# A change to a kernel

A Trainium2 kernel in raw Bass. Each change is traced through the code before it is run; then its result is given, and at the end why.

## The inputs

From the reference program:

~~~python
kernel_name = 'mk_seq_postln_d2_jaxref_r8_4bdee6'
~~~

The reference program's inputs, by name, type and shape:

~~~text
L0_attn_x: float32 [8, 256, 256]
L0_attn_Wq: float32 [16, 128, 256]
L0_attn_Wk: float32 [16, 128, 256]
L0_attn_Wv: float32 [16, 128, 256]
L0_ffn_router_w: float32 [256, 16]
L0_ffn_router_b: float32 [16]
L0_ffn_expert_w: float32 [256, 256]
L0_ffn_expert_b: float32 [256]
L1_attn_W: float32 [512, 256]
L1_attn_b: float32 [512]
L1_ffn_rms_weight: float32 [256]
L1_ffn_router_w: float32 [256, 8]
L1_ffn_w_gate: float32 [8, 256, 128]
L1_ffn_w_up: float32 [8, 256, 128]
L1_ffn_w_down: float32 [8, 128, 256]
L1_ffn_sw_gate: float32 [256, 128]
L1_ffn_sw_up: float32 [256, 128]
L1_ffn_sw_down: float32 [128, 256]
~~~

## The kernel

This version passes the check below. Parts that the changes do not touch are left out, as marked.

~~~python
from contextlib import ExitStack
import concourse.bass as bass
from concourse import mybir
F32 = mybir.dt.float32
BF16 = mybir.dt.bfloat16
I32 = mybir.dt.int32
ACT = mybir.ActivationFunctionType
ALU = mybir.AluOpType
AX = mybir.AxisListType
P = 128
NB, T, C = 8, 256, 256
TT = T // P
NT = NB * TT
HC = 128
# ... lines 15 to 20 left out
NEG = -1.0e30
SCALE = float(HD) ** -0.5
LN_EPS = 1e-5
E0 = 16
TOP = NB * T // E0
BITS = 30
E1, TOP1 = 8, 2
FF = 128
RMS_EPS = 1e-6
# ... lines 30 to 35 stand in the diff
    with ExitStack() as whole:
        def keep(name, shape, dt=F32):
            return whole.enter_context(nc.sbuf_tensor(name, shape, dt))
        m = Kept()
        m.x = keep("x", [P, NT, C])
        m.xT = keep("xT", [P, 2, NB * T])
        m.sg = keep("sg", [P, NT, E0])
        m.ident = keep("ident", [P, P])
        m.half_neg = keep("half_neg", [P, NT])
        m.same = keep("same", [P, NB, E0])
# ... lines 46 to 52 stand in the diff
        m.r1w = keep("r1w", [P, 2, E1])
        m.wg = keep("wg", [P, E1 + 1, 2, FF])
        m.wu = keep("wu", [P, E1 + 1, 2, FF])
        m.wd = keep("wd", [FF, E1 + 1, C])
        attention(nc, m, x_in, Wq, Wk, Wv, r0_w, r0_b, e0_w, e0_b, W1, b1, rms_w, r1_w, w_gate, w_up, w_down,
                  sw_gate, sw_up, sw_down)
        rest_of_layers(nc, m, out)
class Kept:
    pass
def attention(nc, m, x_in, Wq, Wk, Wv, r0_w, r0_b, e0_w, e0_b, W1, b1, rms_w, r1_w, w_gate, w_up, w_down,
              sw_gate, sw_up, sw_down):
    with ExitStack() as ctx:
        x, xT, sg, ident, half_neg = m.x, m.xT, m.sg, m.ident, m.half_neg
        def sb(name, shape, dt=F32):
            return ctx.enter_context(nc.sbuf_tensor(name, shape, dt))
        def psum(name, shape, dt=F32):
            return ctx.enter_context(nc.psum_tensor(name, shape, dt))
        def sem(name):
            return ctx.enter_context(nc.semaphore(name))
        def at_least(eng, s, n):
            if n > 0:
                eng.wait_ge(s, n)
# ... lines 75 to 93 left out
        bst = sb("bst", [P, TT, 6])
        mv = sb("mv", [P, TT, 2])
        rstd = sb("rstd", [P, TT])
        shift = sb("shift", [P, TT])
# ... lines 98 to 105 left out
        ld_w = sem("ld_w")
        ld_x = [sem(f"ld_x{b}") for b in range(NB)]
        consts = sem("consts")
        wT_ps, wT_sb = sem("wT_ps"), sem("wT_sb")
        inT_ps, inT_sb = sem("inT_ps"), sem("inT_sb")
        qkv_ps, part_a, part_r, part_b, parts = sem("qkv_ps"), sem("part_a"), sem("part_r"), sem("part_b"), sem("parts")
        fill_ps, k_sb, q_sb = sem("fill_ps"), sem("k_sb"), sem("q_sb")
        a_ps, a_max = sem("a_ps"), sem("a_max")
        nm_tok, nmT_ps, nmT_sb, nm_rows = sem("nm_tok"), sem("nmT_ps"), sem("nmT_sb"), sem("nm_rows")
        b_ps, b_exp, b_cut, pv_ps, o_sb = sem("b_ps"), sem("b_exp"), sem("b_cut"), sem("pv_ps"), sem("o_sb")
        ot_ps = sem("ot_ps")
        ln_mv, ln_rs, ln_x = sem("ln_mv"), sem("ln_rs"), sem("ln_x")
        xT_ps, xT_sb = sem("xT_ps"), sem("xT_sb")
        lg_ps, lg_in, lg_sub, lg_exp, s_tok = sem("lg_ps"), sem("lg_in"), sem("lg_sub"), sem("lg_exp"), sem("s_tok")
        o_div, added, filled = sem("o_div"), sem("added"), sem("filled")
        dve_c, act_c, pool_c = sem("dve_c"), sem("act_c"), sem("pool_c")
        ld_later, masks = sem("ld_later"), sem("masks")
# ... lines 123 to 136 left out
            return misc[fills[f] % 2][:, :].bitcast(BF16).rearrange("p (a r t) -> p a r t", a=2, r=2)
        block = ctx.enter_context(nc.Block())
        @block.sync
        def _(sp):
            sp.dma_start(x[:, 0:TT, :], x_in[0].rearrange("(n p) c -> p n c", p=P)).then_inc(ld_x[0], 16)
            for i, w in enumerate((Wq, Wk, Wv)):
                sp.dma_start(w_nat[:, i, :], w[:, 0:HD, 0:HC]).then_inc(ld_w, 16)
            sp.dma_start(r0w[:, :, :], r0_w.rearrange("(k p) e -> p k e", p=P)).then_inc(ld_w, 16)
            sp.dma_start(rb0[:, :], r0_b.partition_broadcast(P)).then_inc(ld_w, 16)
# ... lines 146 to 152 stand in the diff
                     (m.r1w[:, :, :], r1_w.rearrange("(k p) e -> p k e", p=P)),
                     (m.wg[:, 0, :, :], sw_gate.rearrange("(k p) f -> p k f", p=P)),
                     (m.wu[:, 0, :, :], sw_up.rearrange("(k p) f -> p k f", p=P)), (m.wd[:, 0, :], sw_down),
                     (m.wg[:, 1:, :, :], w_gate.rearrange("e (k p) f -> p e k f", p=P)),
                     (m.wu[:, 1:, :, :], w_up.rearrange("e (k p) f -> p e k f", p=P)),
                     (m.wd[:, 1:, :], w_down.rearrange("e f c -> f e c"))]
            for dst, src in later:
                sp.dma_start(dst, src, allow_slow_non_contiguous=True).then_inc(ld_later, 16)
            for b in range(NB):
                sp.wait_ge(nmT_sb, b + 1)
# ... lines 163 to 166 left out
            sp.wait_ge(ld_later, 16 * len(later))
        N_LDW = 16 * (3 + 2)
        @block.gpsimd
        def _(pool):
            pool.memset(ident[:, :], 0.0).then_inc(pool_c, 1)
            pool.memset(ident_b[:, :], 0.0).then_inc(pool_c, 1)
            pool.memset(causal[:, :, :], 0.0).then_inc(pool_c, 1)
            pool.memset(half_neg[:, :], -0.5).then_inc(pool_c, 1)
            pool.wait_ge(pool_c, 4)
# ... lines 176 to 180 left out
            pool.memset(m.ones[:, :], 1.0).then_inc(pool_c, 1)
# ... lines 182 to 187 left out
            pool.tensor_copy(m.same[:, 1:, :], m.same[:, 0:1, :].to_broadcast([P, NB - 1, E0])).then_inc(masks, 1)
# ... lines 189 to 191 left out
            def cut(b, u, lo, hi):
                pool.wait_ge(b_exp, 12 * b + 6 * u + hi)
                w = P if lo == 0 else T
                part = probs[:, u, lo:hi, :].rearrange("p c (h t) -> p (c h) t", t=w)[:, :, 0:P]
                pool.affine_select(out=part, in_=part, compare_op=ALU.is_ge, fill=0.0, base=0,
                                   pattern=[[0, 8], [1, P]], channel_multiplier=-1).then_inc(b_cut, 1)
            def add_attn(b):
                for t in range(TT):
                    pool.wait_ge(o_div, TT * b + t + 1)
                    xv = x[:, TT * b + t, 0:HC].rearrange("p (r a d) -> p a r d", a=2, d=HD)
                    pool.tensor_tensor(xv, xv, attn[:, t, :, :, :], ALU.add).then_inc(added, 1)
            def normalise(b):
                pool.wait_ge(ln_mv, b + 1)
                pool.tensor_tensor(rstd[:, :], mv[:, :, 1], half_neg[:, 0:TT], ALU.pow).then_inc(ln_rs, 1)
                pool.wait_ge(ln_rs, 2 * b + 1)
                pool.tensor_tensor(shift[:, :], mv[:, :, 0], rstd[:, :], ALU.mult).then_inc(ln_rs, 1)
                pool.wait_ge(ln_rs, 2 * b + 2)
                for t in range(TT):
                    xv = x[:, TT * b + t, :]
                    pool.tensor_scalar(xv, xv, rstd[:, t:t + 1], shift[:, t:t + 1], ALU.mult, ALU.subtract
                                       ).then_inc(ln_x, 1)
# ... lines 213 to 226 left out
        def _(act):
# ... lines 228 to 236 left out
            def qkv_out(b, t):
                act.wait_ge(qkv_ps, TT * b + t + 1)
                bank = misc[(QKV0 + t) % 2]
# ... lines 240 to 270 left out
            def lg_out(b):
                act.wait_ge(lg_sub, b + 1)
                act.activation(sg[:, TT * b:TT * (b + 1), :], lg[:, :, :], ACT.Exp).then_inc(lg_exp, 1)
# ... lines 274 to 303 left out
        def _(dve):
            ticks = [0]
            def tick(ins):
                ticks[0] += 1
                ins.then_inc(dve_c, 1)
                return ticks[0]
# ... lines 310 to 387 left out
            def statistics(b):
                for t in range(TT):
                    dve.wait_ge(added, TT * b + t + 1)
                    v = tick(dve.bn_stats(bst[:, t, :], x[:, TT * b + t, :]))
                at_least(dve, ln_x, TT * b)
                for t in range(TT):
                    dve.wait_ge(dve_c, v)
                    v = tick(dve.bn_aggr(mv[:, t, :], bst[:, t, :]))
                dve.wait_ge(dve_c, v)
                dve.tensor_scalar(mv[:, :, 1], mv[:, :, 1], LN_EPS, None, ALU.add).then_inc(ln_mv, 1)
# ... lines 398 to 440 left out
        def _(pe):
            pe.wait_ge(consts, N_CONST)
            pe.wait_ge(ld_w, N_LDW)
            for i in range(3):
                mm = pe.transpose(misc[0][:, i * P:(i + 1) * P], w_nat[:, i, :], ident[:, :])
            mm.then_inc(wT_ps, 1)
            pe.wait_ge(wT_sb, 1)
            def scores_a(b, k):
                n = 12 * b + k
                u, c, par, pairs = chunk(k)
                bank = abank[n % 2]
# ... lines 452 to 459 left out
                for j, pair in enumerate(pairs):
                    mm = pe.matmul(bank[:, j * w:(j + 1) * w], qT[:, b % 2, par, pair, t * P:(t + 1) * P],
                                   kT[:, b % 2, pair, 0:w], start=False, stop=True, skip_group_check=True)
                mm.then_inc(a_ps, 1)
            def scores_b(b, k):
                n = 12 * b + k
                u, c, par, pairs = chunk(k)
                bank = bbank[n % 3]
# ... lines 468 to 471 left out
                for j, pair in enumerate(pairs):
                    mm = pe.matmul(bank[:, j * w:(j + 1) * w], kT[:, b % 2, pair, s0:s0 + P],
                                   qT[:, b % 2, par, pair, t0:T], start=True, stop=True)
                mm.then_inc(b_ps, 1)
            def values(b, u):
                pe.wait_ge(b_cut, 4 * b + 2 * u + 2)
                at_least(pe, o_sb, 2 * b + u)
                for par in range(2):
# ... lines 480 to 484 left out
                    for j in range(4):
                        h = 8 * u + 2 * j + par
                        mm = pe.matmul(obank[32 * j:32 * j + 32, par * T + P:(par + 1) * T], vaug[:, b % 3, 1, h, :],
# ... lines 488 to 495 left out
            def nm_rows_T(b):
                free_bank(b + 1, NMT)
                pe.wait_ge(nm_tok, b + 1)
                for t in range(TT):
                    mm = pe.transpose(misc[NMT % 2][:, :].bitcast(BF16)[0:48, t * P:(t + 1) * P],
                                      nm[:, t, :, :, :].rearrange("p a i r -> p (a i r)"), ident_b[:, :])
                mm.then_inc(nmT_ps, 1)
            def o_T(b, t):
# ... lines 504 to 506 left out
                for par in range(2):
                    for u in range(2):
                        g = par * 2 + u
                        mm = pe.transpose(misc[(OT0 + t) % 2][:, g * P:(g + 1) * P],
                                          oT[:, b % 2, u, par, t * P:(t + 1) * P], ident[:, :])
                mm.then_inc(ot_ps, 1)
            def in_tr(b):
                free_bank(b - 1, INT)
                pe.wait_ge(ld_x[b], 16)
                for t in range(TT):
                    mm = pe.transpose(misc[INT % 2][:, t * P:(t + 1) * P], x[:, TT * b + t, 0:HC], ident[:, :])
# ... lines 518 to 523 left out
            def fill(b, f):
# ... lines 525 to 527 left out
                for a in range(2):
                    for r in range(2):
                        for t in range(TT):
                            pair = 2 * f + r
                            mm = pe.transpose(view[:, a, r, t, :],
# ... lines 533 to 535 left out
            def x_T(b):
                free_bank(b + 2, XT)
                pe.wait_ge(ln_x, TT * (b + 1))
                for k in range(2):
                    for t in range(TT):
                        mm = pe.transpose(misc[XT % 2][:, (k * TT + t) * P:(k * TT + t + 1) * P],
                                          x[:, TT * b + t, k * P:(k + 1) * P], ident[:, :])
                mm.then_inc(xT_ps, 1)
            def logits(b):
                free_bank(b + 2, LG)
                pe.wait_ge(xT_sb, b + 1)
                for t in range(TT):
                    for k in range(2):
                        mm = pe.matmul(misc[LG % 2][:, t * E0:(t + 1) * E0],
                                       xT[:, k, (TT * b + t) * P:(TT * b + t + 1) * P], r0w[:, k, :],
                                       start=(k == 0), stop=(k == 1))
                mm.then_inc(lg_ps, 1)
# ... lines 553 to 583 left out
def rest_of_layers(nc, m, out):
    with ExitStack() as ctx:
        x, xT, sg, ident, half_neg = m.x, m.xT, m.sg, m.ident, m.half_neg
        def sb(name, shape, dt=F32):
            return ctx.enter_context(nc.sbuf_tensor(name, shape, dt))
        def psum(name, shape, dt=F32):
            return ctx.enter_context(nc.psum_tensor(name, shape, dt))
        def sem(name):
            return ctx.enter_context(nc.semaphore(name))
        def at_least(eng, s, n):
            if n > 0:
                eng.wait_ge(s, n)
# ... lines 596 to 605 left out
        y0 = sb("y0", [P, NT, C])
        w1T = sb("w1T", [P, 2, 2 * C])
        b1h = sb("b1h", [P, 2])
        gate = sb("gate", [P, 2, NB * T])
        val = sb("val", [P, 2, NB * T])
        hid = sb("hid", [P, 2, NB * T])
        bst = sb("bst2", [P, NT, 6])
        mv = sb("mv2", [P, NT, 2])
        rstd = sb("rstd2", [P, NT])
        shift = sb("shift2", [P, NT])
        sq = sb("sq", [P, C])
        ss = sb("ss", [P, NT])
        rr = sb("rr", [P, NT])
        xr = sb("xr", [P, QT, C])
        hT = sb("hT", [P, 2, NB * T])
        lg1 = sb("lg1", [P, QT, E1])
        red = sb("red", [P, QT])
# ... lines 623 to 639 stand in the diff
                                                  sem("h_ps"), sem("h_add"))
        sq_ok, ms_ok, xr_ok, xr_ps, hT_ok = sem("sq_ok"), sem("ms_ok"), sem("xr_ok"), sem("xr_ps"), sem("hT_ok")
        lg_ps, lg_rd, lg_sub, lg_exp, w_ok = sem("lg1_ps"), sem("lg1_rd"), sem("lg1_sub"), sem("lg1_exp"), sem("w_ok")
# ... lines 643 to 650 stand in the diff
                sp.wait_ge(ln_x[2], QT * (q + 1))
                for h in range(2):
                    sp.dma_start(out[2 * q + h].rearrange("(n p) c -> p n c", p=P),
                                 x[:, QT * q + TT * h:QT * q + TT * (h + 1), :]).then_inc(stored, 16)
# ... lines 655 to 696 stand in the diff
                act.wait_ge(w1_ps, k + 1)
                act.copy(w1T[:, k, :], mm[k][:, :]).then_inc(w1_sb, 1)
            act.mul(b1h[:, :], m.b1[:, 0:2], 0.5).then_inc(act_c, 1)
            for i in range(NT // 2):
                act.wait_ge(y0_ps, i + 1)
                act.copy(y0[:, 2 * i:2 * i + 2, :], mm[i % 4][:, :].rearrange("p (n c) -> p n c", n=2)
                         ).then_inc(y0_sb, 1)
            act.wait_ge(act_c, 1)
            def x2_out(q):
# ... lines 706 to 723 stand in the diff
                for k in range(2):
                    act.wait_ge(xr_ps, 2 * q + k + 1)
                    act.activation(hT[:, k, QN * q:QN * (q + 1)], tr[k][:, :], ACT.Copy,
                                   scale=m.rms[:, k:k + 1]).then_inc(hT_ok, 1)
# ... lines 728 to 746 stand in the diff
            def tick(ins):
                ticks[0] += 1
                ins.then_inc(dve_c, 1)
                return ticks[0]
            dve.wait_ge(pr_ps, 1)
            dve.tensor_copy(prob[:, :, :], tr[0][:, 0:2 * P].rearrange("p (j t) -> p j t", j=2)).then_inc(pr_sb, 1)
            dve.memset(cand[:, :], 1 << (BITS - 1)).then_inc(cand_ok, 1)
            dve.wait_ge(pr_sb, 1)
            for r in range(BITS):
# ... lines 756 to 758 left out
                dve.tensor_scalar(over[:, :, :].rearrange("p j t -> p (j t)"),
                                  prob[:, :, :].rearrange("p j t -> p (j t)"), cand[:, :].bitcast(F32), None,
                                  ALU.is_ge, ALU.add, accum_out=cnt[:, 0:1]).then_inc(counted, 1)
# ... lines 762 to 764 left out
                dve.wait_ge(dve_c, v)
                dve.scalar_tensor_tensor(cand[:, :], flip[:, :], bit >> 1, cand[:, :], ALU.bitwise_xor,
                                         ALU.bitwise_xor).then_inc(cand_ok, 1)
            dve.wait_ge(cand_ok, BITS + 1)
# ... lines 769 to 775 left out
            dve.wait_ge(counted, BITS + 1)
            for j in range(2):
                v = tick(dve.tensor_tensor_scan(nth[:, j, :], m.ones[:, :], tie[:, j, :], 0.0, ALU.mult, ALU.add))
            dve.wait_ge(totals, BITS + 1)
            v = tick(dve.tensor_copy(tot[:, :], tr[1][:, 2:7]))
            dve.wait_ge(dve_c, v)
            v = tick(dve.tensor_scalar(lim[:, 0:1], tot[:, 0:1], -1.0, float(TOP), ALU.mult, ALU.add))
            dve.wait_ge(dve_c, v)
            v = tick(dve.tensor_tensor(lim[:, 1:2], lim[:, 0:1], tot[:, 1:2], ALU.subtract))
            dve.wait_ge(dve_c, v)
            v = tick(dve.tensor_tensor(lim[:, :], lim[:, :], tot[:, 3:5], ALU.subtract))
            dve.wait_ge(dve_c, v)
            for j in range(2):
                v = tick(dve.scalar_tensor_tensor(tie[:, j, :], nth[:, j, :], lim[:, j:j + 1], tie[:, j, :],
                                                  ALU.is_le, ALU.mult))
            dve.wait_ge(dve_c, v)
            v = tick(dve.tensor_tensor(over[:, :, :], over[:, :, :], tie[:, :, :], ALU.add))
            dve.wait_ge(dve_c, v)
            dve.tensor_tensor(over[:, :, :], over[:, :, :], prob[:, :, :], ALU.mult).then_inc(chosen, 1)
            dve.wait_ge(g_ps, 1)
            dve.tensor_reduce(gsum[:, :].rearrange("p (j c) -> p j c", j=2),
                              tr[0][:, 0:2 * P].rearrange("p (j c e) -> p j c e", j=2, e=E0), AX.X, ALU.add
                              ).then_inc(g_sb, 1)
# ... lines 799 to 823 stand in the diff
                                                   ALU.add)
                    w.then_inc(scanned, 1)
            def add_hidden(q):
                for i in range(2):
                    dve.wait_ge(h_ps, 2 * q + i + 1)
                    xv = x[:, QT * q + 2 * i:QT * q + 2 * i + 2, :]
                    dve.tensor_tensor(xv, xv, tr[i][:, :].rearrange("p (n c) -> p n c", n=2), ALU.add
                                      ).then_inc(h_add, 1)
                dve.wait_ge(h_add, 2 * (q + 1))
                statistics(1, q)
            def mean_square(q):
# ... lines 835 to 849 stand in the diff
                v = tick(dve.reciprocal(red[:, :], red[:, :]))
                dve.wait_ge(dve_c, v)
                v = tick(dve.tensor_tensor(p1[:, :, :], p1[:, :, :], red[:, :].unsqueeze(2).to_broadcast(wide),
                                           ALU.mult))
                dve.wait_ge(dve_c, v)
                for n in range(QT):
                    v = tick(dve.max(top[:, n, :], p1[:, n, :]))
                dve.wait_ge(dve_c, v)
                v = tick(dve.tensor_tensor(red[:, :], top[:, :, 0], top[:, :, 1], ALU.add))
                v = tick(dve.memset(top[:, :, TOP1:], -1.0))
                dve.wait_ge(dve_c, v)
                v = tick(dve.reciprocal(red[:, :], red[:, :]))
                wv = w1[:, QT * q:QT * (q + 1), :]
                for n in range(QT):
                    v = tick(dve.match_replace(out=w1[:, QT * q + n, :], in_to_replace=top[:, n, :],
                                               in_values=p1[:, n, :], imm_value=0.0))
# ... lines 866 to 889 stand in the diff
                        dve.wait_ge(dn_ps, 2 * i + t // 2 + 1)
# ... lines 891 to 911 stand in the diff
                w = pe.transpose(tr[0][:, j * P:(j + 1) * P],
                                 sg[:, NB * j:NB * (j + 1), :].rearrange("p c e -> p (c e)"), ident[:, :])
            w.then_inc(pr_ps, 1)
            for k in range(2):
                for d in range(4):
# ... lines 917 to 944 stand in the diff
            pe.wait_ge(chosen, 1)
# ... lines 946 to 986 stand in the diff
                            w = pe.transpose(tr[i][:, (2 * t + k) * P:(2 * t + k + 1) * P],
                                             hid[:, k, n * P:(n + 1) * P], ident[:, :])
# ... lines 989 to 1031 stand in the diff
                        at_least(pe, dn_add, QT * (i - 1) + t + 2)
                    w = pe.matmul(dn[t // 2][:, (t % 2) * C:(t % 2 + 1) * C], act_in[:, i % 2, t * P:(t + 1) * P],
# ... lines 1034 to 1044 stand in the diff
def kernel(**inputs):
    import numpy as np
    import concourse.bacc as bacc
    from concourse.bass_utils import run_bass_kernel_spmd
    nc = bacc.Bacc("TRN2", target_bir_lowering=False, num_devices=1)
    arrays, args = {}, []
    for name in INPUTS:
        a = np.ascontiguousarray(inputs[name])
        arrays[f"in_{name}"] = a
        args.append(nc.dram_tensor(f"in_{name}", a.shape, mybir.dt.from_np(a.dtype), kind="ExternalInput").ap())
# ... lines 1055 to 1057 left out
~~~

## The check

Each version is built for the chip and then run in the instruction-level simulator with its race detector on. The run must end, and the outputs must be finite and agree with the reference within bounds. A version can fail by a data race, a semaphore race, a deadlock, NaN or inf, wrong values, a read of memory that it has not written, or a refusal by the build. The simulator fills memory that was never written with NaN and refuses most reads of bytes that still belong to an earlier tile. The race detector takes semaphore waits and drains, with what follows from them, as order. Queue order serves between TensorE's matmuls and transposes, except in the row-tile case below; on another engine it does not order a compute instruction's write after an earlier compute instruction's read, whatever the distance. It also counts as data races, when nothing orders them, two engines on one PSUM bank and 32-partition quadrant, reads included; two matmuls from different row tiles of one tiling mode into one bank and quadrant; and two Pool instructions in which different Q7 cores both read or both write the same 16 partitions, the cores being counted from each operand's start partition. A wait on an engine's compute instruction covers its earlier compute instructions. Most reads of SBUF or PSUM bytes last written under another tensor's name are refused, padding included.

## Change 1, to the kernel above

~~~diff
--- before.py
+++ after.py
@@ -30,6 +30,8 @@
 Q = 4
 QT = NT // Q
 QN = QT * P
+BEGIN = (0, 1, 2, 16)
+FIRST_EXPERT = 12
 MISC = 12
 def program(nc, x_in, Wq, Wk, Wv, r0_w, r0_b, e0_w, e0_b, W1, b1, rms_w, r1_w, w_gate, w_up, w_down,
             sw_gate, sw_up, sw_down, out):
@@ -46,7 +48,7 @@
         m.before = keep("before", [P, NB, E0])
         m.ones = keep("ones", [P, P])
         m.e0w = keep("e0w", [P, 2, C])
-        m.e0b = keep("e0b", [1, C])
+        m.e0b = keep("e0b", [P, C])
         m.w1_nat = keep("w1_nat", [P, 4, C])
         m.b1 = keep("b1s", [P, 4])
         m.rms = keep("rms", [P, 2])
@@ -146,7 +148,7 @@
             for b in range(1, NB):
                 sp.dma_start(x[:, TT * b:TT * (b + 1), :],
                              x_in[b].rearrange("(n p) c -> p n c", p=P)).then_inc(ld_x[b], 16)
-            later = [(m.e0w[:, :, :], e0_w.rearrange("(k p) c -> p k c", p=P)), (m.e0b[:, :], e0_b.unsqueeze(0)),
+            later = [(m.e0w[:, :, :], e0_w.rearrange("(k p) c -> p k c", p=P)), (m.e0b[:, :], e0_b.partition_broadcast(P)),
                      (m.w1_nat[:, :, :], W1.rearrange("(n p) c -> p n c", p=P)),
                      (m.b1[:, :], b1.rearrange("(n p) -> p n", p=P)),
                      (m.rms[:, :], rms_w.rearrange("(k p) -> p k", p=P)),
@@ -623,17 +625,20 @@
         p1 = sb("p1", [P, QT, E1])
         top = sb("top", [P, QT, E1])
         w1 = sb("w1", [P, NT, E1])
-        sil = sb("sil", [P, 2, QN])
+        half = sb("half", [P, 2, QN])
         act_in = sb("act_in", [P, 2, QN])
         tr = [psum(f"tr{i}", [P, 512]) for i in range(2)]
         mm = [psum(f"mm{i}", [P, 512]) for i in range(4)]
+        zb, gb, ub = mm[0:2], mm[2], mm[3]
         dn = [psum(f"dn{i}", [P, 512]) for i in range(2)]
+        y0_ok = sem("y0_ok")
         pr_ps, pr_sb, w1_ps, w1_sb = sem("pr_ps"), sem("pr_sb"), sem("w1_ps"), sem("w1_sb")
         cand_ok, counted, totals = sem("cand_ok"), sem("counted"), sem("totals")
         y0_ps, y0_sb = sem("y0_ps"), sem("y0_sb")
         chosen, g_ps, g_sb = sem("chosen"), sem("g_ps"), sem("g_sb")
         ln_mv = [sem(f"ln{i}_mv") for i in range(3)]
-        ln_rs = sem("ln_rs2")
+        ln_rs = [sem(f"ln{i}_rs") for i in range(3)]
+        rr_ok = sem("rr_ok")
         ln_x = [sem(f"ln{i}_x") for i in range(3)]
         x2_ps, x2_sb = sem("x2_ps"), sem("x2_sb")
         z_ps, z_sb, g_ok, scanned, h_ps, h_add = (sem("z_ps"), sem("z_sb"), sem("g_ok"), sem("scanned"),
@@ -643,8 +648,51 @@
         gu_ps, sil_ok, act_ok, dn_ps, dn_add = sem("gu_ps"), sem("sil_ok"), sem("act_ok"), sem("dn_ps"), sem("dn_add")
         dve_c, act_c, pool_c = sem("dve_c2"), sem("act_c2"), sem("pool_c2")
         stored = sem("stored")
+        mul_ok = sem("mul_ok")
         EX = E1 + 1
+        (ADD, NORM, TURN, LIN0, LIN1, SCAN, HID, NORM1, RMS, TURN1, ROUTE0, ROUTE1) = range(12)
+        STAGES = 12
+        steps = []
+        for t in range(FIRST_EXPERT + Q * EX + 1):
+            stages = [(t - b, q) for q, b in enumerate(BEGIN) if 0 <= t - b < STAGES]
+            steps.append((t - FIRST_EXPERT, stages))
+        tr_uses = []
+        for _, stages in steps:
+            for g, q in stages:
+                if g in (TURN, HID, TURN1, ROUTE0):
+                    tr_uses.append((g, q))
+        tr_read = {TURN: x2_sb, HID: h_add, TURN1: hT_ok}
         block = ctx.enter_context(nc.Block())
+        def tr_free(pe, g, q, i):
+            k = tr_uses.index((g, q))
+            if k == 0:
+                return pe.wait_ge(g_sb, 1)
+            before = tr_uses[:k] if i == 0 else [u for u in tr_uses[:k] if u[0] != ROUTE0]
+            if not before:
+                return pe.wait_ge(g_sb, 1)
+            pg, pq = before[-1]
+            if pg == ROUTE0:
+                pe.wait_ge(lg_sub, pq + 1)
+            else:
+                pe.wait_ge(tr_read[pg], 2 * pq + i + 1)
+        def follow(emit_stage, emit_expert):
+            for i, stages in steps:
+                if 0 <= i <= Q * EX:
+                    emit_expert(i, lambda: [emit_stage(g, q) for g, q in stages])
+                else:
+                    for g, q in stages:
+                        emit_stage(g, q)
+        def normalise(eng, i, q, tiles):
+            eng.wait_ge(ln_rs[i], 2 * (q + 1))
+            for n in tiles:
+                n += QT * q
+                if eng is nc.scalar:
+                    w = nc.scalar.activation(x[:, n, :], x[:, n, :], ACT.Identity, bias=shift[:, n:n + 1],
+                                             scale=rstd[:, n:n + 1])
+                else:
+                    w = eng.tensor_scalar(x[:, n, :], x[:, n, :], rstd[:, n:n + 1], shift[:, n:n + 1], ALU.mult,
+                                          ALU.add)
+                w.then_inc(ln_x[i], 1)
         @block.sync
         def _(sp):
             for q in range(Q):
@@ -655,42 +703,42 @@
             sp.wait_ge(stored, 16 * NB)
         @block.gpsimd
         def _(pool):
-            rs = [0]
-            def normalise(i, q):
+            for i in range(NT // 2):
+                pool.wait_ge(y0_sb, i + 1)
+                yv = y0[:, 2 * i:2 * i + 2, :]
+                pool.tensor_tensor(yv, yv, m.e0b[:, :].unsqueeze(1).to_broadcast([P, 2, C]), ALU.add
+                                   ).then_inc(y0_ok, 1)
+            def scales(i, q):
                 n0, n1 = QT * q, QT * (q + 1)
                 pool.wait_ge(ln_mv[i], q + 1)
-                pool.tensor_tensor(rstd[:, n0:n1], mv[:, n0:n1, 1], half_neg[:, 0:QT], ALU.pow).then_inc(ln_rs, 1)
-                pool.wait_ge(ln_rs, rs[0] + 1)
-                pool.tensor_tensor(shift[:, n0:n1], mv[:, n0:n1, 0], rstd[:, n0:n1], ALU.mult).then_inc(ln_rs, 1)
-                pool.wait_ge(ln_rs, rs[0] + 2)
-                rs[0] += 2
-                for n in range(n0, n1):
-                    pool.tensor_scalar(x[:, n, :], x[:, n, :], rstd[:, n:n + 1], shift[:, n:n + 1], ALU.mult,
-                                       ALU.subtract).then_inc(ln_x[i], 1)
-            def sigmoid(q):
-                for k in range(2):
-                    pool.wait_ge(z_sb, 4 * q + k + 1)
-                    gv = gate[:, k, QN * q:QN * (q + 1)]
-                    pool.tensor_scalar(gv, gv, 0.5, 0.5, ALU.mult, ALU.add).then_inc(g_ok, 1)
+                if i > 0:
+                    pool.wait_ge(ln_x[i - 1], n1)
+                pool.tensor_tensor(rstd[:, n0:n1], mv[:, n0:n1, 1], half_neg[:, 0:QT], ALU.pow
+                                   ).then_inc(ln_rs[i], 1)
+                pool.wait_ge(ln_rs[i], 2 * q + 1)
+                pool.tensor_tensor(shift[:, n0:n1], mv[:, n0:n1, 0], rstd[:, n0:n1], ALU.mult).then_inc(ln_rs[i], 1)
+            def sigmoid(q, k):
+                pool.wait_ge(z_sb, 4 * q + 2 * k + 1)
+                gv = gate[:, k, QN * q:QN * (q + 1)]
+                pool.tensor_scalar(gv, gv, 0.5, 0.5, ALU.mult, ALU.add).then_inc(g_ok, 1)
             def over_rms(q):
                 n0, n1 = QT * q, QT * (q + 1)
                 pool.wait_ge(ms_ok, q + 1)
-                pool.tensor_tensor(rr[:, n0:n1], ss[:, n0:n1], half_neg[:, 0:QT], ALU.pow).then_inc(pool_c, 1)
-                pool.wait_ge(pool_c, q + 1)
-                at_least(pool, xr_ps, 2 * q)
-                for n in range(n0, n1):
-                    pool.tensor_scalar(xr[:, n - n0, :], x[:, n, :], rr[:, n:n + 1], None, ALU.mult
-                                       ).then_inc(xr_ok, 1)
-            for s in range(Q + 2):
-                if s < Q:
-                    normalise(0, s)
-                    sigmoid(s)
-                if 0 <= s - 1 < Q:
-                    normalise(1, s - 1)
-                if 0 <= s - 2 < Q:
-                    over_rms(s - 2)
-            for q in range(Q):
-                normalise(2, q)
+                pool.tensor_tensor(rr[:, n0:n1], ss[:, n0:n1], half_neg[:, 0:QT], ALU.pow).then_inc(rr_ok, 1)
+            def stage(g, q):
+                if g == ADD:
+                    scales(0, q)
+                elif g in (LIN0, LIN1):
+                    sigmoid(q, g - LIN0)
+                elif g == HID:
+                    scales(1, q)
+                elif g == RMS:
+                    over_rms(q)
+            def expert(i, side):
+                if i > 0 and i % EX == 0:
+                    scales(2, i // EX - 1)
+                side()
+            follow(stage, expert)
         @block.scalar
         def _(act):
             for k in range(2):
@@ -706,18 +754,16 @@
                 for k in range(2):
                     act.wait_ge(x2_ps, 2 * q + k + 1)
                     act.copy(xT[:, k, QN * q:QN * (q + 1)], tr[k][:, :]).then_inc(x2_sb, 1)
-            def squash(q):
-                for d in range(4):
-                    act.wait_ge(z_ps, 4 * q + d + 1)
-                    if d < 2:
-                        act.activation(gate[:, d, QN * q:QN * (q + 1)], mm[d][:, :], ACT.Tanh, bias=b1h[:, d:d + 1],
-                                       scale=0.5).then_inc(z_sb, 1)
-                    else:
-                        act.activation(val[:, d - 2, QN * q:QN * (q + 1)], mm[d][:, :], ACT.Tanh,
-                                       bias=m.b1[:, d:d + 1]).then_inc(z_sb, 1)
+            def squash(q, k):
+                act.wait_ge(z_ps, 4 * q + 2 * k + 1)
+                act.activation(gate[:, k, QN * q:QN * (q + 1)], zb[0][:, :], ACT.Tanh, bias=b1h[:, k:k + 1],
+                               scale=0.5).then_inc(z_sb, 1)
+                act.wait_ge(z_ps, 4 * q + 2 * k + 2)
+                act.activation(val[:, k, QN * q:QN * (q + 1)], zb[1][:, :], ACT.Tanh,
+                               bias=m.b1[:, 2 + k:3 + k]).then_inc(z_sb, 1)
             def squares(q):
+                act.wait_ge(ln_x[1], QT * (q + 1))
                 for n in range(QT * q, QT * (q + 1)):
-                    act.wait_ge(ln_x[1], n + 1)
                     at_least(act, sq_ok, n)
                     act.activation(sq[:, :], x[:, n, :], ACT.Square, accum_out=ss[:, n:n + 1]).then_inc(sq_ok, 1)
             def hT_out(q):
@@ -728,19 +774,29 @@
             def lg_out(q):
                 act.wait_ge(lg_sub, q + 1)
                 act.activation(p1[:, :, :], lg1[:, :, :], ACT.Exp).then_inc(lg_exp, 1)
-            for s in range(Q + 2):
-                if s < Q:
-                    x2_out(s)
-                    squash(s)
-                if 0 <= s - 1 < Q:
-                    squares(s - 1)
-                if 0 <= s - 2 < Q:
-                    hT_out(s - 2)
-                    lg_out(s - 2)
-            for i in range(Q * EX):
-                act.wait_ge(gu_ps, 2 * i + 1)
-                at_least(act, act_ok, i - 1)
-                act.activation(sil[:, i % 2, :], mm[2 * (i % 2)][:, :], ACT.Silu).then_inc(sil_ok, 1)
+            def stage(g, q):
+                if g == NORM:
+                    normalise(act, 0, q, range(2, QT))
+                elif g == TURN:
+                    x2_out(q)
+                elif g in (LIN0, LIN1):
+                    squash(q, g - LIN0)
+                elif g == NORM1:
+                    normalise(act, 1, q, range(2, QT))
+                    squares(q)
+                elif g == TURN1:
+                    hT_out(q)
+                elif g == ROUTE0:
+                    lg_out(q)
+            def expert(i, side):
+                if i < Q * EX:
+                    act.wait_ge(gu_ps, 2 * i + 1)
+                    at_least(act, act_ok, i - 1)
+                    act.activation(half[:, i % 2, :], gb[:, :], ACT.Tanh, scale=0.5).then_inc(sil_ok, 1)
+                if i > 0 and i % EX == 0:
+                    normalise(act, 2, i // EX - 1, range(2, QT))
+                side()
+            follow(stage, expert)
         @block.vector
         def _(dve):
             ticks = [0]
@@ -799,25 +855,25 @@
             dve.wait_ge(g_sb, 1)
             def statistics(i, q):
                 n0, n1 = QT * q, QT * (q + 1)
-                v = 0
                 for n in range(n0, n1):
                     v = tick(dve.bn_stats(bst[:, n, :], x[:, n, :]))
+                dve.wait_ge(dve_c, v)
                 for n in range(n0, n1):
-                    dve.wait_ge(dve_c, v - (n1 - 1 - n) if n == n0 else v)
-                    w = tick(dve.bn_aggr(mv[:, n, :], bst[:, n, :]))
-                dve.wait_ge(dve_c, w)
+                    v = tick(dve.bn_aggr(mv[:, n, :], bst[:, n, :]))
+                dve.wait_ge(dve_c, v)
+                tick(dve.tensor_scalar(mv[:, n0:n1, 0], mv[:, n0:n1, 0], -1.0, None, ALU.mult))
                 dve.tensor_scalar(mv[:, n0:n1, 1], mv[:, n0:n1, 1], LN_EPS, None, ALU.add).then_inc(ln_mv[i], 1)
             def add_experts(q):
-                dve.wait_ge(y0_sb, QT // 2 * (q + 1))
+                dve.wait_ge(y0_ok, QT // 2 * (q + 1))
                 for n in range(QT * q, QT * (q + 1)):
                     v = tick(dve.scalar_tensor_tensor(x[:, n, :], y0[:, n, :], gsum[:, n:n + 1], x[:, n, :],
                                                       ALU.mult, ALU.add))
                 dve.wait_ge(dve_c, v)
                 statistics(0, q)
             def recur(q):
-                dve.wait_ge(g_ok, 2 * (q + 1))
-                dve.wait_ge(z_sb, 4 * (q + 1))
                 for k in range(2):
+                    dve.wait_ge(g_ok, 2 * q + k + 1)
+                    dve.wait_ge(z_sb, 4 * q + 2 * k + 2)
                     for h in range(2):
                         at = slice(QN * q + T * h, QN * q + T * (h + 1))
                         w = dve.tensor_tensor_scan(hid[:, k, at], gate[:, k, at], val[:, k, at], 0.0, ALU.mult,
@@ -835,15 +891,22 @@
                 n0, n1 = QT * q, QT * (q + 1)
                 dve.wait_ge(sq_ok, n1)
                 dve.tensor_scalar(ss[:, n0:n1], ss[:, n0:n1], 1.0 / C, RMS_EPS, ALU.mult, ALU.add).then_inc(ms_ok, 1)
-            def route(q):
-                wide = [P, QT, E1]
+            def over_rms(q):
+                dve.wait_ge(rr_ok, q + 1)
+                at_least(dve, xr_ps, 2 * q)
+                for t in range(QT):
+                    n = QT * q + t
+                    dve.tensor_scalar(xr[:, t, :], x[:, n, :], rr[:, n:n + 1], None, ALU.mult).then_inc(xr_ok, 1)
+            wide = [P, QT, E1]
+            def route_in(q):
                 dve.wait_ge(lg_ps, q + 1)
                 at_least(dve, w_ok, q)
-                z = mm[0][:, 0:QT * E1].rearrange("p (n e) -> p n e", e=E1)
+                z = tr[0][:, 0:QT * E1].rearrange("p (n e) -> p n e", e=E1)
                 v = tick(dve.tensor_reduce(red[:, :], z, AX.X, ALU.max))
                 dve.wait_ge(dve_c, v)
                 dve.tensor_tensor(lg1[:, :, :], z, red[:, :].unsqueeze(2).to_broadcast(wide), ALU.subtract
                                   ).then_inc(lg_sub, 1)
+            def route_out(q):
                 dve.wait_ge(lg_exp, q + 1)
                 v = tick(dve.tensor_reduce(red[:, :], p1[:, :, :], AX.X, ALU.add))
                 dve.wait_ge(dve_c, v)
@@ -866,24 +929,39 @@
                 dve.wait_ge(dve_c, v)
                 v = tick(dve.tensor_tensor(wv, p1[:, :, :], wv, ALU.subtract))
                 dve.wait_ge(dve_c, v)
-                dve.tensor_tensor(wv, wv, red[:, :].unsqueeze(2).to_broadcast(wide), ALU.mult).then_inc(w_ok, 1)
-            for s in range(Q + 2):
-                if s < Q:
-                    add_experts(s)
-                    recur(s)
-                if 0 <= s - 1 < Q:
-                    add_hidden(s - 1)
-                    mean_square(s - 1)
-                if 0 <= s - 2 < Q:
-                    route(s - 2)
+                dve.scalar_tensor_tensor(wv, wv, 0.5, red[:, :].unsqueeze(2).to_broadcast(wide), ALU.mult, ALU.mult
+                                         ).then_inc(w_ok, 1)
+            def stage(g, q):
+                if g == ADD:
+                    add_experts(q)
+                elif g == NORM:
+                    normalise(dve, 0, q, range(2))
+                elif g == SCAN:
+                    recur(q)
+                elif g == HID:
+                    add_hidden(q)
+                elif g == NORM1:
+                    normalise(dve, 1, q, range(2))
+                elif g == RMS:
+                    mean_square(q)
+                elif g == TURN1:
+                    over_rms(q)
+                elif g == ROUTE0:
+                    route_in(q)
+                elif g == ROUTE1:
+                    route_out(q)
             def gated(i):
+                h = half[:, i % 2, :]
                 dve.wait_ge(sil_ok, i + 1)
+                dve.scalar_tensor_tensor(h, h, 1.0, gb[:, :], ALU.add, ALU.mult).then_inc(mul_ok, 1)
                 dve.wait_ge(gu_ps, 2 * (i + 1))
                 at_least(dve, dn_ps, 2 * (i - 1))
-                dve.tensor_tensor(act_in[:, i % 2, :], sil[:, i % 2, :], mm[2 * (i % 2) + 1][:, :], ALU.mult
-                                  ).then_inc(act_ok, 1)
-            def add_down(q, e):
-                i = EX * q + e
+                dve.wait_ge(mul_ok, i + 1)
+                dve.tensor_tensor(act_in[:, i % 2, :], h, ub[:, :], ALU.mult).then_inc(act_ok, 1)
+            def add_down(i):
+                q, e = divmod(i, EX)
+                if e == 1:
+                    dve.wait_ge(w_ok, q + 1)
                 for t in range(QT):
                     n = QT * q + t
                     if t % 2 == 0:
@@ -891,21 +969,20 @@
                     if e > 0:
                         dve.wait_ge(dn_add, QT * (i - 1) + t + 1)
                     d = dn[t // 2][:, (t % 2) * C:(t % 2 + 1) * C]
-                    if e == 0:
-                        w = dve.tensor_tensor(x[:, n, :], x[:, n, :], d, ALU.add)
-                    else:
-                        w = dve.scalar_tensor_tensor(x[:, n, :], d, w1[:, n, e - 1:e], x[:, n, :], ALU.mult, ALU.add)
-                    w.then_inc(dn_add, 1)
-            dve.wait_ge(w_ok, Q)
-            for i in range(Q * EX + 1):
+                    share = 0.5 if e == 0 else w1[:, n, e - 1:e]
+                    dve.scalar_tensor_tensor(x[:, n, :], d, share, x[:, n, :], ALU.mult, ALU.add
+                                             ).then_inc(dn_add, 1)
+            def expert(i, side):
                 if i < Q * EX:
                     gated(i)
                 if i > 0:
-                    q, e = divmod(i - 1, EX)
-                    add_down(q, e)
-                    if e == EX - 1:
-                        dve.wait_ge(dn_add, QT * i)
-                        statistics(2, q)
+                    add_down(i - 1)
+                side()
+                if i > 0 and i % EX == 0:
+                    dve.wait_ge(dn_add, QT * i)
+                    statistics(2, i // EX - 1)
+                    normalise(dve, 2, i // EX - 1, range(2))
+            follow(stage, expert)
         @block.tensor
         def _(pe):
             for j in range(2):
@@ -917,28 +994,23 @@
                     w = pe.transpose(mm[k][:, d * P:(d + 1) * P], m.w1_nat[:, d, k * P:(k + 1) * P], ident[:, :])
                 w.then_inc(w1_ps, 1)
             def y0_piece(k):
-                n, part = divmod(k, 3)
+                n, part = divmod(k, 2)
                 i = n // 2
-                dst = mm[i % 4][:, (n % 2) * C:(n % 2 + 1) * C]
                 if n % 2 == 0 and part == 0:
                     pe.wait_ge(w1_sb, 2)
                     at_least(pe, y0_sb, i - 3)
-                if part == 0:
-                    pe.matmul(dst, m.ones[0:1, :], m.e0b[:, :], start=True, stop=False)
-                else:
-                    w = pe.matmul(dst, xT[:, part - 1, n * P:(n + 1) * P], m.e0w[:, part - 1, :], start=False,
-                                  stop=(part == 2))
-                    if part == 2 and n % 2 == 1:
-                        w.then_inc(y0_ps, 1)
+                w = pe.matmul(mm[i % 4][:, (n % 2) * C:(n % 2 + 1) * C], xT[:, part, n * P:(n + 1) * P],
+                              m.e0w[:, part, :], start=(part == 0), stop=(part == 1))
+                if part == 1 and n % 2 == 1:
+                    w.then_inc(y0_ps, 1)
             same = m.same[:, :, :].rearrange("p c e -> p (c e)")
             before = m.before[:, :, :].rearrange("p c e -> p (c e)")
             for r in range(BITS):
                 pe.wait_ge(counted, r + 1)
                 at_least(pe, cand_ok, r)
                 pe.matmul(tr[1][:, r % 2:r % 2 + 1], same, cnt[:, 0:1], start=True, stop=True).then_inc(totals, 1)
-                for k in range(2 * r, 2 * r + 2):
-                    if k < 3 * NT:
-                        y0_piece(k)
+                for k in range(2 * NT * r // BITS, 2 * NT * (r + 1) // BITS):
+                    y0_piece(k)
             pe.wait_ge(counted, BITS + 1)
             pe.matmul(tr[1][:, 2:5], same, cnt[:, :], start=True, stop=True)
             pe.matmul(tr[1][:, 5:7], before, cnt[:, 1:3], start=True, stop=True).then_inc(totals, 1)
@@ -946,41 +1018,29 @@
             for j in range(2):
                 w = pe.transpose(tr[0][:, j * P:(j + 1) * P], over[:, j, :], ident[:, :])
             w.then_inc(g_ps, 1)
+            pe.wait_ge(y0_sb, NT // 2)
             def x2_T(q):
                 pe.wait_ge(ln_x[0], QT * (q + 1))
-                if q == 0:
-                    pe.wait_ge(g_sb, 1)
                 for k in range(2):
-                    if q == 1:
-                        pe.wait_ge(x2_sb, k + 1)
-                    if q >= 2:
-                        at_least(pe, h_add, 2 * (q - 2) + k + 1)
-                    if q >= 3:
-                        at_least(pe, hT_ok, 2 * (q - 3) + k + 1)
+                    tr_free(pe, TURN, q, k)
                     for t in range(QT):
                         w = pe.transpose(tr[k][:, t * P:(t + 1) * P], x[:, QT * q + t, k * P:(k + 1) * P],
                                          ident[:, :])
                     w.then_inc(x2_ps, 1)
-            def linear(q):
-                for d in range(4):
-                    for k in range(2):
-                        if d == 0:
-                            pe.wait_ge(x2_sb, 2 * q + k + 1)
-                        if k == 0:
-                            at_least(pe, z_sb, 4 * (q - 1) + d + 1)
-                            if q == 0:
-                                pe.wait_ge(y0_sb, NT // 2)
-                            if q >= 3 and d == 0:
-                                pe.wait_ge(lg_sub, q - 2)
-                        w = pe.matmul(mm[d][:, :], w1T[:, k, d * P:(d + 1) * P], xT[:, k, QN * q:QN * (q + 1)],
-                                      start=(k == 0), stop=(k == 1))
+            def linear(q, k):
+                for j in range(2):
+                    d = 2 * j + k
+                    at_least(pe, z_sb, 4 * q + 2 * k + j - 1)
+                    for c in range(2):
+                        if k == 0 and j == 0:
+                            pe.wait_ge(x2_sb, 2 * q + c + 1)
+                        w = pe.matmul(zb[j][:, :], w1T[:, c, d * P:(d + 1) * P], xT[:, c, QN * q:QN * (q + 1)],
+                                      start=(c == 0), stop=(c == 1))
                     w.then_inc(z_ps, 1)
             def hidden_T(q):
                 pe.wait_ge(scanned, 2 * (q + 1))
-                pe.wait_ge(x2_sb, 2 * min(q + 2, Q))
                 for i in range(2):
-                    if q >= 2:
-                        pe.wait_ge(hT_ok, 2 * (q - 2) + i + 1)
+                    tr_free(pe, HID, q, i)
                     for t in range(2):
                         for k in range(2):
                             n = QT * q + 2 * i + t
@@ -989,43 +1049,43 @@
                     w.then_inc(h_ps, 1)
             def h_T(q):
                 pe.wait_ge(xr_ok, QT * (q + 1))
-                pe.wait_ge(h_add, 2 * min(q + 2, Q))
                 for k in range(2):
+                    tr_free(pe, TURN1, q, k)
                     for t in range(QT):
                         w = pe.transpose(tr[k][:, t * P:(t + 1) * P], xr[:, t, k * P:(k + 1) * P], ident[:, :])
                     w.then_inc(xr_ps, 1)
             def logits(q):
                 pe.wait_ge(hT_ok, 2 * (q + 1))
-                pe.wait_ge(z_sb, 4 * min(q + 3, Q))
-                at_least(pe, lg_sub, q)
+                tr_free(pe, ROUTE0, q, 0)
                 for t in range(QT):
                     for k in range(2):
                         n = QT * q + t
-                        w = pe.matmul(mm[0][:, t * E1:(t + 1) * E1], hT[:, k, n * P:(n + 1) * P], m.r1w[:, k, :],
+                        w = pe.matmul(tr[0][:, t * E1:(t + 1) * E1], hT[:, k, n * P:(n + 1) * P], m.r1w[:, k, :],
                                       start=(k == 0), stop=(k == 1))
                 w.then_inc(lg_ps, 1)
-            for s in range(Q + 2):
-                if s < Q:
-                    x2_T(s)
-                    linear(s)
-                if 0 <= s - 1 < Q:
-                    hidden_T(s - 1)
-                if 0 <= s - 2 < Q:
-                    h_T(s - 2)
-                    logits(s - 2)
-            def gate_up(q, e):
-                i = EX * q + e
-                if i == 0:
-                    pe.wait_ge(lg_sub, Q)
-                at_least(pe, sil_ok, i - 1)
-                at_least(pe, act_ok, i - 1)
-                for j, weights in enumerate((m.wg, m.wu)):
+            def stage(g, q):
+                if g == TURN:
+                    x2_T(q)
+                elif g in (LIN0, LIN1):
+                    linear(q, g - LIN0)
+                elif g == HID:
+                    hidden_T(q)
+                elif g == TURN1:
+                    h_T(q)
+                elif g == ROUTE0:
+                    logits(q)
+            def gate_up(i):
+                q, e = divmod(i, EX)
+                if e == 0:
+                    pe.wait_ge(hT_ok, 2 * (q + 1))
+                for j, (bank, weights, free) in enumerate(((gb, m.wg, mul_ok), (ub, m.wu, act_ok))):
+                    at_least(pe, free, i)
                     for k in range(2):
-                        w = pe.matmul(mm[2 * (i % 2) + j][:, :], weights[:, e, k, :], hT[:, k, QN * q:QN * (q + 1)],
+                        w = pe.matmul(bank[:, :], weights[:, e, k, :], hT[:, k, QN * q:QN * (q + 1)],
                                       start=(k == 0), stop=(k == 1))
                     w.then_inc(gu_ps, 1)
-            def down(q, e):
-                i = EX * q + e
+            def down(i):
+                e = i % EX
                 pe.wait_ge(act_ok, i + 1)
                 for t in range(QT):
                     if t % 2 == 0:
@@ -1034,11 +1094,13 @@
                                   m.wd[:, e, :], start=True, stop=True)
                     if t % 2 == 1:
                         w.then_inc(dn_ps, 1)
-            for i in range(Q * EX + 1):
+            def expert(i, side):
                 if i < Q * EX:
-                    gate_up(*divmod(i, EX))
+                    gate_up(i)
+                side()
                 if i > 0:
-                    down(*divmod(i - 1, EX))
+                    down(i - 1)
+            follow(stage, expert)
 INPUTS = ["L0_attn_x", "L0_attn_Wq", "L0_attn_Wk", "L0_attn_Wv", "L0_ffn_router_w", "L0_ffn_router_b",
           "L0_ffn_expert_w", "L0_ffn_expert_b", "L1_attn_W", "L1_attn_b", "L1_ffn_rms_weight", "L1_ffn_router_w",
           "L1_ffn_w_gate", "L1_ffn_w_up", "L1_ffn_w_down", "L1_ffn_sw_gate", "L1_ffn_sw_up", "L1_ffn_sw_down"]
~~~

### Trace

1. The hunks, in order.
 - Constants: `BEGIN = (0, 1, 2, 16)`, `FIRST_EXPERT = 12`.
 - `e0b` grows to `[P, C]`, loaded by `partition_broadcast`.
 - `sil` becomes `half`; `zb, gb, ub` name the `mm` banks; `y0_ok`, `rr_ok`, `mul_ok` and three `ln_rs` are new.
 - The schedule: `steps`, `tr_uses`, `tr_free`, `follow`, and a shared `normalise`.
 - Pool: adds `e0b` into `y0`, `scales`, per-k `sigmoid`, `over_rms` reduced to the power.
 - ACT: tiles 2 and 3 of each `normalise`, per-k `squash`, Tanh instead of Silu.
 - DVE: negated mean, tiles 0 and 1 of `normalise`, `over_rms`, a split router, a 0.5 factor, `gated` in two instructions.
 - PE: 32 `y0` pieces without the bias matmul, `zb` banks for `linear`, logits in `tr[0]`, `gb`/`ub` for experts.

2. `e0b` and `y0`. A `[1, C]` tensor already costs its 1 KiB on all partitions, so space does not grow. Pool waits `y0_sb, i + 1`, adds in place and raises `y0_ok`; DVE waits `QT // 2 * (q + 1)`. For q=0 that is 2, covering tiles 0 to 3. The pieces run from `2 * NT * r // BITS`: r=0 gives 0..0, r=15 gives 16, r=29 gives 30 and 31. All 32 are issued, and `start=(part == 0)` replaces the bias matmul. Closed.

3. `zb`. Write number m = 4q+2k+j goes to bank j and waits `z_sb >= m - 1`; the previous user of that bank was m-2, whose read makes `z_sb` m-1. At t=4 the order is (LIN1, q0) then (LIN0, q1), so the numbering is consecutive; q3 comes at t=19 and 20. d = 2j+k selects gate k and value k, with biases `b1h[:, k]` and `m.b1[:, 2 + k]`. Before first use PE has `pe.wait_ge(y0_sb, NT // 2)`. Closed.

4. `tr`. Uses run T0 T1 T2 H0 H1 H2 N0 R0 N1 R1 N2 R2 T3 H3 N3 R3 (T=TURN, H=HID, N=TURN1, R=ROUTE0). For N1, bank 0 waits `lg_sub >= 1` and bank 1 skips R0 and waits `hT_ok >= 2`. T3 waits `lg_sub >= 3` for bank 0 and `hT_ok >= 6` for bank 1. Each is the last reader of that bank. Closed.

5. Experts. `gb` is read by ACT, then by DVE after `sil_ok`; the next gate matmul waits `mul_ok >= i`, the up matmul `act_ok >= i`. `half` slot i%2 is rewritten after `act_ok >= i-1`. The product is (1+tanh(g/2))·g·u, twice SiLU·u, and `share` carries the missing 0.5 (immediate for e=0, folded into `w1` otherwise). Values agree.

6. Can the new order deadlock? At i=0 PE waits `hT_ok >= 2`, raised at t=9. `w_ok` for q=3 is raised at t=27 (i=15) and needed by `add_down(28)`. At i=9 (t=21) ACT waits in `normalise` before `side()`, while DVE runs `recur(3)` first; that needs `z_sb >= 16`, issued by ACT at t=20. No cycle appears.

7. `normalise` increments one semaphore, `ln_x[i]`, from two engines: DVE for `range(2)`, ACT for `range(2, QT)`. PE's first consumer is `pe.wait_ge(ln_x[0], QT * (q + 1))`, for q=0 the value 4. Intended: two DVE and two ACT increments of q=0. Can other increments supply the four?
 - DVE at t=1: `normalise(dve, 0, 0, range(2))`, bringing two; then `add_experts(1)`, which raises `ln_mv[0]` to 2.
 - Pool at t=1: `scales(0, 1)` waits `ln_mv[0] >= 2`. The `ln_x` wait there is under `if i > 0`, so i=0 has none. It raises `ln_rs[0]` to 4.
 - DVE at t=2: `normalise(dve, 0, 1, range(2))` waits only `ln_rs[0] >= 4`, and brings two more.
 So DVE alone can make `ln_x[0]` equal to 4.

8. Is ACT's share of q=0 ordered before that by another route? At t=0 and t=1, DVE's waits are on `ln_rs`, `y0_ok` and its own semaphores. `y0_ok` follows from ACT's `y0` copies, but those are issued before ACT's `normalise(act, 0, 0, ...)`, so they say nothing about it. Pool waits on ACT only through `y0_sb`; its first `z_sb` wait is at t=3. The engines have separate instruction streams that synchronize only through semaphores, as the Trainium skill states (Trainium Architecture — The Big Picture). Nothing therefore orders ACT's two q=0 increments before DVE's two q=1 increments.

9. Consequence. PE at t=2 may pass the wait with tiles 2 and 3 of q=0 not normalised, and `x2_T(0)` reads `x[:, 2, :]` and `x[:, 3, :]`, which ACT still writes. For q=1, `ln_x[0] >= 8` needs at least two ACT increments, since DVE can bring only six from q=0 to 2 early; two from ACT would be its q=0 tiles, so the same ambiguity appears again. In the expected timing ACT finishes first, because DVE has four adds, four statistics and Pool's power in between, so values would most likely come out right. The fault lies in the order, not in a likely number.

10. The reverse direction and other layers. ACT cannot run ahead: its q=1 needs `ln_mv[0] >= 2`, raised by DVE after its own q=0 tiles. For `ln_x[1]`, DVE at t=8 runs `mean_square(0)` first, which waits `sq_ok >= 4`, and `squares(0)` follows ACT's q=0 tiles; only then does NORM1 for q=1 come. For `ln_x[2]`, consecutive groups lie nine experts apart and DVE's `sil_ok` waits follow ACT's normalisation. Those are ordered; `ln_x[0]` is the exception, q3 apart.

11. Remaining places. `shift` is -mean·rstd and is added, so the sign agrees. `rstd` for i=1 is overwritten only after `ln_x[0]` reaches n1; by then `add_hidden(q)` has followed PE's TURN. The comparison `eng is nc.scalar` depends on the block handing over that same object, which the printed lines do not show.

12. Weighing. Banks, counts of `tr`, values and space hold. The first fault met is PE's `ln_x[0] >= 4`, which either ACT's q=0 increments or DVE's q=1 increments can complete. A detector that takes only semaphore waits as order should report that as a semaphore race at the first TURN; the unordered read of `x` is its data-side shadow. A pass would need the detector to judge only the observed order. The forecast is a semaphore race.

Verdict before the run: it fails with a semaphore race (chance of passing: 22 in 100).

### Result

The version failed with a semaphore race.

~~~text
SemaphoreRace: DVE (I-4189) increments semaphore 172:ln0_x from 4 to 5 and is not ordered after PE (I-5270)'s wait for it >= 4, which can be met by Activation (I-3661) (incremented it to 3), Activation (I-3662) (incremented it to 4) and also by Activation (I-3661) (incremented it to 3) and this update: on hardware the wait may pass after either.
~~~

## Trying a fix

Steps 7 to 9 found it: PE's ln0_x >= 4 is completable by Activation's I-3662 or DVE's I-4189. Each share must wait for its predecessor. Separately, step 6 missed a cycle at i=13: PE's h_T(3) awaits xr_ok before down(12); DVE's add_down(12) awaits dn_ps before over_rms(3).

~~~diff
--- before.py
+++ after.py
@@ -684,4 +684,5 @@
                         emit_stage(g, q)
         def normalise(eng, i, q, tiles):
+            at_least(eng, ln_x[i], QT * q)
             eng.wait_ge(ln_rs[i], 2 * (q + 1))
             for n in tiles:
@@ -1098,7 +1099,7 @@
                 if i < Q * EX:
                     gate_up(i)
-                side()
                 if i > 0:
                     down(i - 1)
+                side()
             follow(stage, expert)
 INPUTS = ["L0_attn_x", "L0_attn_Wq", "L0_attn_Wk", "L0_attn_Wv", "L0_ffn_router_w", "L0_ffn_router_b",
~~~

Both engines now wait for all four increments of group q-1, so every later increment follows those that PE's wait counted; the other ln_x semaphores get the same order. Group 0 waits for nothing, and the new waits look only backwards. With down before side, DVE can finish add_down(12) and reach over_rms(3). Left-out lines or another hidden hazard remain the risk; no tensor or semaphore is added, so a pass is likely. Chance of passing: 83 in 100.

The patched version passed the check.

The pass confirms both hunks together: the race on `ln_x[0]` no longer shows and the run ends; the patched version was not run on a chip. The first hunk cures the fault; for `ln_x[1]` and `ln_x[2]` its waits repeat order already there. No run tested the second hunk alone. It gives up issuing PE's `side()` ahead of `down(i - 1)`'s `act_ok` wait. "Group 0 waits for nothing" holds of the new wait alone; its `ln_rs[i]` wait remains.

## Why change 1 failed

An increment that a wait did not count is safe when ordered after the wait, or after the increments that the wait counted. Before the change Pool alone raised `ln_x`, so one engine's order protected the count.

A chip is exposed too: PE could transpose an x tile that ACT has not finished writing. The Trainium skill (Trainium Architecture — The Big Picture) says engines synchronise only through semaphores and calls unsynced access a real hazard.

The second fault, read from the code and reported by no run, follows another rule: two engines must not each place a wait ahead of the work that the other is waiting for.

The trace in hindsight. Steps 7 and 8 decided it. Step 7's case, DVE alone making 4, is possible by the code; the message names a milder mix that still includes ACT. Step 9's expectation that ACT finishes first matches the reported order of the increments.

Step 6's "No cycle appears" is false by the printed code. It followed ACT and DVE at i=9 but not PE and DVE at i=13, where q=3 reaches TURN1 inside the expert steps. The race was reported before any run could show that deadlock.

Step 11 left `eng is nc.scalar` open; no message settles it directly.

To carry over. When a change splits work between two engines that raise one counting semaphore, check whether one engine's next-round increments can reach the waiter's count before the other engine's current round is done. When side work is interleaved into a main loop, compare where each engine places it.
